# A change to a kernel

A Trainium2 kernel in raw Bass. Each change is traced through the code before it is run; then its result is given, and at the end why.

## The inputs

From the reference program:

~~~python
kernel_name = 'mk_macaron_d1_jaxref_r4_4d12ae'
~~~

The reference program's inputs, by name, type and shape:

~~~text
L0_attn_x: float32 [8, 1024, 256]
L0_attn_maa_x: float32 [256]
L0_attn_maa_w: float32 [256]
L0_attn_maa_k: float32 [256]
L0_attn_maa_v: float32 [256]
L0_attn_maa_r: float32 [256]
L0_attn_maa_g: float32 [256]
L0_attn_maa_w1: float32 [256, 160]
L0_attn_maa_w2: float32 [5, 32, 256]
L0_attn_Wr: float32 [256, 256]
L0_attn_Wk: float32 [256, 256]
L0_attn_Wv: float32 [256, 256]
L0_attn_Wo: float32 [256, 256]
L0_attn_gate_w1: float32 [256, 64]
L0_attn_gate_w2: float32 [64, 256]
L0_attn_time_decay: float32 [256]
L0_attn_decay_w1: float32 [256, 64]
L0_attn_decay_w2: float32 [64, 256]
L0_attn_u: float32 [4, 64]
L0_attn_ln_g: float32 [256]
L0_attn_ln_b: float32 [256]
L0_ffn_router_w: float32 [16, 256]
L0_ffn_router_b: float32 [16]
L0_ffn_w1: float32 [16, 256, 1024]
L0_ffn_b1: float32 [16, 1024]
L0_ffn_w2: float32 [16, 1024, 256]
L0_ffn_b2: float32 [16, 256]
~~~

## The kernel

This version passes the check below. Parts that the changes do not touch are left out, as marked.

~~~python
import concourse.bass as bass
from concourse import mybir
from contextlib import ExitStack
F32 = mybir.dt.float32
F32R = mybir.dt.float32r
U32 = mybir.dt.uint32
ALU = mybir.AluOpType
ACT = mybir.ActivationFunctionType
AX = mybir.AxisListType
P = 128
T = 8192
SEQ = 1024
D = 256
DC = D // P
E = 16
TOPK = 2
# ... lines 17 to 19 left out
NT = T // P
GQ = 4
NG = NT // GQ
GT = GQ * P
BS = 256
NB = CAP // BS
H = 4
N = 64
LEVELS = 7
# ... lines 29 to 48 left out
    def __init__(self, eng, sem, base=0):
        self.eng, self.sem, self.base, self.n = eng, sem, base, 0
# ... lines 51 to 96 left out
        def sb(name, shape, dt=F32):
            return ctx.enter_context(nc.sbuf_tensor(f"{tag}r_{name}", shape, dt))
        def ps(name, shape):
            return ctx.enter_context(nc.psum_tensor(f"{tag}r_{name}", shape, F32))
        def sem(name):
            return S.sem(f"{tag}_{name}")
        RING = 4
        XRING = 8
        xin = [sb(f"xin{u}", [P, GQ, D]) for u in range(XRING)]
        row = [sb(f"row{u}", [P, GQ, ROW]) for u in range(RING)]
# ... lines 107 to 134 left out
        scattered = [sem(f"scattered{u}") for u in range(RING)]
# ... lines 136 to 150 left out
        tiles = lambda g: slice(g * GQ, (g + 1) * GQ)
# ... lines 152 to 302 left out
                def prefix(g):
                    u = g % 2
                    pe.wait_ge(counts_ready, g + 1)
                    pe.wait_ge(seen_ready, g + 1)
                    pe.matmul(pC[u][:, :, :], S.before[:, :], cnt[u][:, :, :], start=True, stop=False)
                    for j in range(GQ - 1):
                        pe.matmul(pC[u][:, j + 1:, :], S.ones[:, :],
                                  cnt[u][:, j:j + 1, :].to_broadcast([P, GQ - 1 - j, E]), start=False, stop=False)
                    pe.matmul(pC[u][:, :, :], S.ones[:, :], seen[u][:, :].unsqueeze(1).to_broadcast([P, GQ, E]),
                              start=False, stop=True).then_inc(prefix_ready, 1)
# ... lines 313 to 339 left out
                def normalise(g):
                    u = g % 2
                    act.wait_ge(shift_ready, g + 1)
                    if g >= RING:
                        act.wait_ge(scattered[g % RING], g // RING * (16 * GQ * TOPK))
                    for q in range(GQ):
                        t = act.activation(row[g % RING][:, q, 0:D], xin[g % XRING][:, q, :], ACT.Identity,
                                           bias=shift[u][:, q:q + 1], scale=rstd[u][:, q:q + 1])
                    t.then_inc(xn_ready, 1)
# ... lines 349 to 383 left out
def experts(nc, S, tag):
    with ExitStack() as ctx:
        def sb(name, shape, dt=F32):
            return ctx.enter_context(nc.sbuf_tensor(f"{tag}e_{name}", shape, dt))
        def ps(name, shape):
            return ctx.enter_context(nc.psum_tensor(f"{tag}e_{name}", shape, F32))
        def sem(name):
            return S.sem(f"{tag}_{name}")
# ... lines 392 to 395 left out
        UNITS = CAP // BS
# ... lines 397 to 409 left out
        to = [sb(f"to{m}", [P, 2], U32) for m in range(UNITS)]
# ... lines 411 to 420 left out
        turned = sem("turned")
# ... lines 422 to 453 left out
        with nc.Block() as block:
# ... lines 455 to 634 left out
            def _(dve):
# ... lines 636 to 639 left out
                def split_x(i, u, m):
# ... lines 641 to 643 left out
                    ts = slice(m % 2 * BS, m % 2 * BS + BS)
# ... lines 645 to 665 left out
                def out(i, u, m):
# ... lines 667 to 677 left out
                    dve.tensor_tensor(ob[m][:, :, :], pO[:, banks, D:2 * D],
                                      b2[u][:, :].unsqueeze(1).to_broadcast([P, 2, D]), ALU.add).then_inc(out_part, 1)
                    dve.wait_ge(out_part, n + 1)
                    dve.tensor_tensor(ob[m][:, :, :], pO[:, banks, 0:D], ob[m][:, :, :],
                                      ALU.add).then_inc(out_ready, 1)
# ... lines 683 to 717 left out
def mix_and_route(nc, S):
    with ExitStack() as ctx:
        def sb(name, shape, dt=F32):
# ... lines 721 to 727 stand in the diff
        mv = sb("mv", [P, GQ, 2])
        rstd = [sb(f"rstd{u}", [P, GQ]) for u in range(2)]
        shift = [sb(f"shift{u}", [P, GQ]) for u in range(2)]
        xT = [sb(f"xT{u}", [P, DC, GT + 1]) for u in range(2)]
# ... lines 732 to 743 stand in the diff
        RP = [sb(f"RP{u}", [P, DC, GT]) for u in range(2)]
        KS = [sb(f"KS{u}", [P, DC, GT]) for u in range(2)]
        RU = sb("RU", [P, DC, GT])
        V = [sb(f"V{u}", [P, GQ, D]) for u in range(2)]
        G = [sb(f"G{u}", [P, GQ, D]) for u in range(2)]
        A = sb("A", [P, 2 * 2 * GQ, N])
        Af = sb("Af", [P, 2 * 2 * GQ, P])
        KR = sb("KR", [P, GQ, D])
        xn = KR
# ... lines 753 to 759 stand in the diff
        minus_half = sb("minus_half", [P, GQ * H])
        rvar = sb("rvar", [P, GQ * H])
        row = [sb(f"row{u}", [P, GQ, ROW]) for u in range(RING)]
        sidx = [sb(f"sidx{u}", [P, GQ, TOPK], U32) for u in range(RING)]
# ... lines 764 to 786 left out
        ch = sb("ch", [P, 8, DC])
        maa_w1 = sb("maa_w1", [P, DC, P + N])
        maa_w2 = sb("maa_w2", [P, D])
        maa_w2r = sb("maa_w2r", [N, D])
        Wr, Wk, Wv, Wo = (sb(n, [P, DC, D]) for n in ("Wr", "Wk", "Wv", "Wo"))
# ... lines 792 to 794 left out
        dgw2 = sb("dgw2", [P, D])
        ln_g = sb("ln_g", [P, D])
        ln_b = sb("ln_b", [P, D])
        PP = ctx.enter_context(nc.psum_tensor("m_PP", [P, 2, GT], F32))
# ... lines 799 to 803 left out
        STRIPS = [0, 4, 1, 2]
        REST = 3
# ... lines 806 to 815 left out
        x_loaded = [sem(f"x_loaded{u}") for u in range(XIN)]
        x_stored = [sem(f"x_stored{u}") for u in range(XOUT)]
# ... lines 818 to 824 left out
        rate_ready, w_ready, tot_done, rp_done, ks_done = (
            sem(n) for n in ("rate_ready", "w_ready", "tot_done", "rp_done", "ks_done"))
# ... lines 827 to 832 stand in the diff
        rshift_ready, rown_ready, row_ready, dif_ready, ex_ready, counts_ready, seen_ready = (
            sem(n) for n in ("rshift_ready", "rown_ready", "row_ready", "dif_ready", "ex_ready", "counts_ready",
# ... lines 835 to 837 left out
        scattered = [sem(f"scattered{u}") for u in range(RING)]
        in_grp, out_grp = (S.acc[a][0:T, :].rearrange("(g q p) d -> g p q d", p=P, q=GQ) for a in "ab")
        STEPS = range(-2, NG + 3)
        live = lambda g: 0 <= g < NG
        tiles = lambda g: slice(g * GQ, (g + 1) * GQ)
        KRT, IN, ROUTE, YG = "KRT", "IN", "ROUTE", "YG"
        turns, fills, roots, turn_of = {}, {}, {}, [0] * NBK
        for s in STEPS:
            for name, g in ((KRT, s - 1), (ROUTE, s - 2), (IN, s + 2), (YG, s - 1)):
                if live(g):
                    turns[name, g] = len(turns)
# ... lines 849 to 862 stand in the diff
                    turn_of[k] += 1
        def hold(eng, s, n):
            if n > 0:
                eng.wait_ge(s, n)
        def bank(name, g):
            return B[fills[name, g][0]]
        def filled(eng, name, g):
            if live(g):
                k, n = fills[name, g]
                eng.wait_ge(full[k], n + 1)
        def drained(eng, name, g):
            if live(g):
                k, n = fills[name, g]
                eng.wait_ge(free[k], n + 1)
        def drains(ins, name, g):
            ins.then_inc(free[fills[name, g][0]], 1)
        def turned(eng, name, g):
            if live(g):
                eng.wait_ge(pt_full, turns[name, g] + 1)
# ... lines 882 to 885 left out
            return g // 2 * 14 + g % 2 * 8
# ... lines 887 to 893 stand in the diff
        flat = lambda t: t[:, :, :].rearrange("p c t -> p (c t)")
# ... lines 895 to 898 left out
        with nc.Block() as block:
            @block.sync
            def _(sp):
                def load(g):
                    if live(g):
                        drained(sp, "O1", g - XIN)
                        sp.dma_start(xin[g % XIN][:, :, :], in_grp[g]).then_inc(x_loaded[g % XIN], 16)
                for g in range(3):
                    load(g)
                for dst, src in loads:
                    sp.dma_start(dst, src).then_inc(weights_loaded, 16)
# ... lines 910 to 912 left out
                for g in range(NG):
                    drained(sp, "O0", g)
                    drained(sp, "O1", g)
                    sp.dma_start(out_grp[g], xout[g % XOUT][:, :, :]).then_inc(x_stored[g % XOUT], 16)
                    load(g + XIN)
                for u in range(XOUT):
                    sp.wait_ge(x_stored[u], len(range(u, NG, XOUT)) * 16)
            @block.vector
            def _(dve):
# ... lines 922 to 932 left out
                def norm_in(g):
                    dve.wait_ge(x_loaded[g % XIN], g // XIN * 16 + 16)
# ... lines 935 to 953 left out
                def centre_wv():
# ... lines 955 to 960 left out
                    dve.tensor_tensor(by_head, by_head, wv_mean[:, :].unsqueeze(2).to_broadcast([P, DC * H, N]),
# ... lines 962 to 968 stand in the diff
                    filled(dve, "LG", g - 1)
                    for k in range(DC):
                        dve.scalar_tensor_tensor(out=xxx[:, k, :], in0=xx[:, k, :], scalar=ch[:, 0, k:k + 1],
                                                 in1=x[:, k, 1:GT + 1], op0=ALU.mult,
                                                 op1=ALU.add).then_inc(xxx_ready, 1)
                def mix_in(g, m):
                    f, k = mix_of(m)
                    filled(dve, f"M{m}", g)
                    hold(dve, mixed, g * 10 + m - TMP + 1)
# ... lines 978 to 989 stand in the diff
                        hold(dve, af_ready, g * 3)
                        hold(dve, prod_used, g * 7)
# ... lines 992 to 997 left out
                    to, frm = A[:, :, :], PP[:, :, :].rearrange("p h (a n) -> p (h a) n", n=N)
# ... lines 999 to 1007 left out
                def decay_right(g, l):
                    dve.wait_ge(prod_ready, g * 8 + l + 2)
                    if l == 0:
                        dve.wait_ge(w_ready, g + 1)
# ... lines 1012 to 1041 left out
                    dve.sem_inc(free[fills["U", g][0]], 1)
# ... lines 1043 to 1074 left out
                    drains(dve.tensor_tensor(logit[:, :, :], bank("L", g)[:, 0:GQ * E].rearrange("p (q e) -> p q e", e=E),
                                             S.rb[:, :].unsqueeze(1).to_broadcast([P, GQ, E]), ALU.add), "L", g)
# ... lines 1077 to 1114 left out
                def assign(g):
# ... lines 1116 to 1126 left out
                    if g >= RING:
                        dve.wait_ge(scattered[w], g // RING * (16 * GQ * TOPK))
# ... lines 1129 to 1151 left out
                def factors(g, l):
                    if live(g):
                        decay_right(g, l)
                        decay_left(g, l)
                def keep(g, n):
                    if live(g):
                        take(g, n)
# ... lines 1159 to 1171 stand in the diff
                        masks()
                        centre_wv()
                    factors(L, 1)
# ... lines 1175 to 1207 stand in the diff
                def totals(g):
                    pool.wait_ge(w_ready, g + 1)
                    for l in range(LEVELS):
# ... lines 1211 to 1217 left out
                        to = part_of[l + 1] if l + 1 < LEVELS else whole[g % 2]
                        pool.tensor_tensor(to[:, :], pieces(l)[:, :, 0], pieces(l)[:, :, 1],
                                           ALU.mult).then_inc(tot_done, 1)
                def mix_add(g, m):
                    f, k = mix_of(m)
                    drained(pool, f"M{m}", g)
                    filled(pool, last_use[f], g - 1)
                    pool.tensor_tensor(xf[f][:, k, :], tmp[m % TMP][:, :], xT[g % 2][:, k, 1:GT + 1],
                                       ALU.add).then_inc(mixed, 1)
                def root(g, m_, r_, h_, ready, done, part):
                    pool.wait_ge(ready, g + 1)
                    pool.tensor_scalar(r_[:, :], m_[:, :, 1], 1e-5, None, ALU.add).then_inc(root_part, 1)
# ... lines 1230 to 1234 left out
                def root_in(g):
                    hold(pool, xn_ready, g - 1)
                    root(g, mv, rstd[g % 2], shift[g % 2], mv_ready, shift_ready, roots[IN, g])
                def root_route(g):
                    hold(pool, rown_ready, g)
                    root(g, rmv, rrstd, rshift, rmv_ready, rshift_ready, roots[ROUTE, g])
                def root_spread(g):
# ... lines 1242 to 1254 stand in the diff
                def gate(g):
                    pool.wait_ge(y_ready, g * 2 + 2)
                    pool.wait_ge(gates_ready, g * 2 + 2)
                    pool.tensor_tensor(Y[:, :, :], Y[:, :, :], G[g % 2][:, :, :], ALU.mult).then_inc(yg_ready, 1)
                def scatter(g, qs):
# ... lines 1260 to 1263 left out
                    for q in qs:
                        if g * GQ + q < SLABS:
                            pool.wait_ge(S.emptied["b"][g * GQ + q], 16)
                        for k in range(TOPK):
                            pool.indirect_dma_start(
                                S.slots["b"][:, :], bass.IndirectOffsetOnAxis(ap=sidx[w][:, q, k:k + 1], axis=0),
                                row[w][:, q, :], None, bounds_check=E * CAP - 1,
                                oob_is_err=False).then_inc(scattered[w], 16)
# ... lines 1272 to 1279 left out
                for s in STEPS:
                    if s == -1:
                        pool.wait_ge(weights_loaded, 16 * len(loads))
# ... lines 1283 to 1309 stand in the diff
                    turned(act, name, g)
                    act.copy(to, PT[:, :, :]).then_inc(pt_free, 1)
# ... lines 1312 to 1317 stand in the diff
                    turned(act, IN, g - 1)
                    filled(act, "U", g - 3)
                    for q in range(GQ):
                        t = act.activation(xn[:, q, :], xin[g % XIN][:, q, :], ACT.Identity,
                                           bias=shift[g % 2][:, q:q + 1], scale=rstd[g % 2][:, q:q + 1])
                    t.then_inc(xn_ready, 1)
                def arrived(g):
                    hold(act, mixed, (g - 1) * 10)
                    hold(act, xxx_ready, (g - 1) * 2)
                    if g == 0:
                        act.wait_ge(cleared, 1)
                    if g % 2:
                        untied(act, IN, g - 1)
                        act.copy(xT[1][:, :, 0:1], xT[0][:, :, GT:GT + 1])
                    untie(IN, g, xT[g % 2][:, :, 1:GT + 1])
                def normalise_route(g):
                    w = g % RING
                    act.wait_ge(rshift_ready, g + 1)
                    if g >= RING:
                        act.wait_ge(scattered[w], g // RING * (16 * GQ * TOPK))
# ... lines 1338 to 1341 left out
                def outputs(g):
                    hold(act, yr_ready, g)
                    turned(act, YG, g - 1)
                    for h in range(2):
                        filled(act, f"Y{h}", g)
                        src = bank(f"Y{h}", g)[:, :].rearrange("p (a n) -> p a n", n=N)
                        at = lambda t: heads(t).rearrange("p (a h) n -> p a h n", h=2)[:, :, h, :]
                        act.copy(at(Y), src).then_inc(y_ready, 1)
                        drains(act.activation(at(Y2), src, ACT.Square), f"Y{h}", g)
                def low(g):
# ... lines 1352 to 1364 stand in the diff
                        filled(act, f"K{k}", g)
                        drains(act.copy(KS[g % 2][:, k, :], bank(f"K{k}", g)[:, :]), f"K{k}", g)
                def queries(g):
                    filled(act, "Y1", g - 2)
                    hold(act, prod_ready, (g - 1) * 8 + 1)
                    for k in range(DC):
                        filled(act, f"R{k}", g)
# ... lines 1372 to 1390 stand in the diff
                    act.activation(wl[:, :], wl[:, :], ACT.Exp).then_inc(rate_ready, 1)
                    act.wait_ge(rate_ready, g + 1)
# ... lines 1393 to 1404 stand in the diff
                def shares(g):
                    act.wait_ge(dif_ready, g + 1)
                    act.activation(ex[g % 2][:, :], dif[g % 2][:, :], ACT.Exp).then_inc(ex_ready, 1)
                for s in STEPS:
                    L, F, X, K, R = s, s + 1, s + 2, s - 1, s - 2
                    if s == -1:
                        act.wait_ge(weights_loaded, 16 * len(loads))
                    if live(K):
                        key_rows(K)
                    if live(F):
# ... lines 1415 to 1449 stand in the diff
                    k, n = fills[name, g]
                    hold(pe, free[k], n)
                    return B[k]
                def fills_up(ins, name, g):
                    ins.then_inc(full[fills[name, g][0]], 1)
                def level(g, n):
                    ks, rp = KS[g % 2], RP[g % 2] if n else RU
                    if n == 0:
                        for name in ("K0", "K1", "R0", "R1"):
                            drained(pe, name, g)
# ... lines 1460 to 1466 left out
                    for r in range(2):
                        for q in range(GQ):
                            to = slice((r * GQ + q) * N, (r * GQ + q + 1) * N)
                            for c in range(2 if n < 7 else 1):
                                ts = slice(q * P + c * N, q * P + c * N + N)
                                ss = ts if n < 7 else slice(q * P + N, q * P + P)
                                for h in range(2):
                                    rows = slice(h * N, h * N + N)
# ... lines 1475 to 1488 left out
                def turn_in(g):
                    pe.wait_ge(xn_ready, g + 1)
                    turn(IN, g, lambda q, k: xn[:, q, k * P:(k + 1) * P], by_channel)
# ... lines 1492 to 1494 left out
                def turn_out(g):
                    pe.wait_ge(yr_ready, g + 1)
                    turn(YG, g, lambda q, k: Y2[:, q, k * P:(k + 1) * P], by_channel)
                def updates(g):
                    untied(pe, KRT, g)
                    drained(pe, "V0", g)
                    drained(pe, "V1", g)
# ... lines 1502 to 1509 left out
                def inside(g):
                    pe.wait_ge(af_ready, g * 3 + 3)
                    for h in range(2):
                        b = fill(f"Y{h}", g)
                        for q in range(GQ):
                            for r in range(2):
                                cs = slice(r * P + h * N, r * P + h * N + N)
                                t = pe.matmul(b[:, q * P + r * N:q * P + r * N + N], Af[:, h * 8 + r * GQ + q, :],
                                              V[g % 2][:, q, cs], start=(q == 0 and r == 0), stop=False,
                                              skip_group_check=True)
                    t.then_inc(av_done, 1)
# ... lines 1521 to 1551 stand in the diff
                    b = {name: fill(name, g) for name in ("DW", "GW")}
                    for k in range(DC):
                        for name, w, f, o in (("DW", dw1, 0, 0), ("GW", gw1, 4, N)):
# ... lines 1555 to 1557 left out
                def project(g, name, w, f):
                    pe.wait_ge(mixed, g * 10 + mixes[f])
                    for a in range(DC):
                        b = fill(f"{name}{a}", g)
# ... lines 1562 to 1573 stand in the diff
                        pe.wait_ge(wv_centred, 1)
                    for a in range(2):
                        b = fill(f"V{a}", g)
                        for q in range(2):
                            for k in range(DC):
                                ts = slice((2 * a + q) * P, (2 * a + q + 1) * P)
# ... lines 1580 to 1593 stand in the diff
                        b = fill(f"O{a}", g)
                        for q in range(2):
                            for k in range(DC):
                                ts = slice((2 * a + q) * P, (2 * a + q + 1) * P)
# ... lines 1598 to 1608 left out
                def prefix(g):
                    u = g % 2
                    pe.wait_ge(counts_ready, g + 1)
                    pe.wait_ge(seen_ready, g + 1)
                    b = fill("C", g)[:, 0:GQ * E].rearrange("p (q e) -> p q e", e=E)
                    pe.matmul(b, S.before[:, :], cnt[u][:, :, :], start=True, stop=False)
                    for j in range(GQ - 1):
                        pe.matmul(b[:, j + 1:, :], S.ones[:, :],
                                  cnt[u][:, j:j + 1, :].to_broadcast([P, GQ - 1 - j, E]), start=False, stop=False)
                    fills_up(pe.matmul(b, S.ones[:, :], seen[u][:, :].unsqueeze(1).to_broadcast([P, GQ, E]),
                                       start=False, stop=True), "C", g)
                for s in STEPS:
                    if s == -2:
                        pe.wait_ge(weights_loaded, 16 * len(loads))
                    L, F, X, K, R = s, s + 1, s + 2, s - 1, s - 2
                    if live(L):
                        level(L, 0)
# ... lines 1626 to 1679 stand in the diff
        self.slots, self.acc, self.emptied = {}, {}, {}
    def sem(self, name):
        s = self.nc.alloc_semaphore(name=name)
        self.stage_sems.append(s)
        return s
# ... lines 1685 to 1697 left out
def program(nc, x, rwT, rb, w1, b1T, w2, b2, chvec, maa_w1, maa_w2, Wr, Wk, Wv, Wo, gw1, gw2, dw1, dw2,
            ln_g, ln_b, out):
    with ExitStack() as ctx:
        S = Shared(nc, ctx)
        def sb(name, shape, dt=F32):
            return ctx.enter_context(nc.sbuf_tensor(name, shape, dt))
        S.var_ready = S.sem("var_ready")
        S.rstd_ready = S.sem("rstd_ready")
        S.passed = S.sem("passed")
        S.spare_zeroed = S.sem("spare_zeroed")
        for a in "ab":
            S.emptied[a] = [S.sem(f"emptied_{a}{j}") for j in range(SLABS)]
        S.n_roots = {"a": 0}
        S.x, S.w1, S.w2, S.out = x, w1, w2, out
# ... lines 1712 to 1715 left out
        S.empty = sb("empty", [P, SLABS, ROW])
        S.spare = sb("spare", [P, SLABS], U32)
        S.token = sb("token", [P, NT], U32)
        S.b1 = sb("b1", [P, E * FC])
        S.b2 = b2
        S.rb = sb("rb", [P, E])
        S.rwT = sb("rwT", [P, DC, E])
        S.eps = sb("eps", [P, 2])
        S.ident = sb("ident", [P, P])
        S.before = sb("before", [P, P])
        S.ones = sb("ones", [P, P])
        S.iota_i = sb("iota_i", [P, E], mybir.dt.int32)
        S.iota_f = sb("iota_f", [P, E])
        rows = lambda w: w.rearrange("(c p) n -> p c n", p=P)
        S.loads = [(S.b1[:, :], b1T), (S.rb[:, :], rb.partition_broadcast(P)), (S.rwT[:, :, :], rows(rwT))]
        S.mix_weights = (chvec, rows(maa_w1), maa_w2, [rows(w) for w in (Wr, Wk, Wv, Wo)], rows(gw1), gw2,
                         rows(dw1), dw2, ln_g, ln_b)
# ... lines 1733 to 1775 left out
~~~

## The check

Each version is built for the chip and then run in the instruction-level simulator with its race detector on. The run must end, and the outputs must be finite and agree with the reference within bounds. A version can fail by a data race, a semaphore race, a deadlock, NaN or inf, wrong values, a read of memory that it has not written, or a refusal by the build. The simulator fills memory that was never written with NaN and refuses most reads of bytes that still belong to an earlier tile. The race detector takes semaphore waits and drains, with what follows from them, as order. Queue order serves between TensorE's matmuls and transposes, except in the row-tile case below; on another engine it does not order a compute instruction's write after an earlier compute instruction's read, whatever the distance. It also counts as data races, when nothing orders them, two engines on one PSUM bank and 32-partition quadrant, reads included; two matmuls from different row tiles of one tiling mode into one bank and quadrant; and two Pool instructions in which different Q7 cores both read or both write the same 16 partitions, the cores being counted from each operand's start partition. A wait on an engine's compute instruction covers its earlier compute instructions. Most reads of SBUF or PSUM bytes last written under another tensor's name are refused, padding included.

## Change 1, to the kernel above

~~~diff
--- before.py
+++ after.py
@@ -721,7 +721,7 @@
             return ctx.enter_context(nc.sbuf_tensor(f"m_{name}", shape, dt))
         def sem(name):
             return S.sem(f"m_{name}")
-        XIN, XOUT, RING = 4, 3, 4
+        XIN, XOUT, RING = 4, 3, 3
         xin = [sb(f"xin{u}", [P, GQ, D]) for u in range(XIN)]
         xout = [sb(f"xout{u}", [P, GQ, D]) for u in range(XOUT)]
         st = sb("st", [P, GQ, 6])
@@ -732,12 +732,12 @@
         xx = sb("xx", [P, DC, GT])
         xxx = sb("xxx", [P, DC, GT])
         lora = sb("lora", [P, GT])
-        lorag = sb("lorag", [N, GT])
+        lorag = sb("lorag", [N, GT // 2])
         TMP = 3
         tmp = [sb(f"tmp{j}", [P, GT]) for j in range(TMP)]
         xf = [sb(f"xf{f}", [P, DC, GT]) for f in range(5)]
-        twg = sb("twg", [P, GT])
-        wl = xx[:, :, :].rearrange("p c t -> p (c t)")
+        twg = [sb(f"twg{u}", [P, GT]) for u in range(2)]
+        wl = sb("wl", [P, DC * GT])
         W = sb("W", [P, DC * GT])
         part_of = [W] + [sb(f"tot{l}", [P, DC * GT >> l]) for l in range(1, LEVELS)]
         whole = [sb(f"whole{u}", [P, DC * GQ]) for u in range(2)]
@@ -753,7 +753,7 @@
         St = sb("St", [P, 2 * GQ, 2, N])
         Y = sb("Y", [P, GQ, D])
         Y2 = sb("Y2", [P, GQ, D])
-        Gb = sb("Gb", [P, GQ, D])
+        Gb = KR
         ygT = sb("ygT", [P, DC, GT])
         var = sb("var", [P, GQ * H])
         mvar = sb("mvar", [P, GQ * H])
@@ -827,6 +827,7 @@
         prod_ready, prod_used, af_ready, av_done = (sem(n) for n in ("prod_ready", "prod_used", "af_ready", "av_done"))
         state_done, y_ready, gates_ready, yg_ready, yr_ready = (
             sem(n) for n in ("state_done", "y_ready", "gates_ready", "yg_ready", "yr_ready"))
+        rest_half = sem("rest_half")
         pt_full, pt_free = sem("pt_full"), sem("pt_free")
         full = [sem(f"full{k}") for k in range(NBK)]
         free = [sem(f"free{k}") for k in range(NBK)]
@@ -849,14 +850,15 @@
             for name, g in ((ROUTE, s - 2), (IN, s + 2)):
                 if live(g):
                     roots[name, g] = 3 * len(roots) + 3
-            order = [("M8", s + 1, 0), ("M9", s + 1, 3), ("DW", s + 1, 1), ("GW", s + 1, 2),
-                     ("U", s - 1, 0), ("K0", s + 1, 3), ("K1", s + 1, 1),
-                     ("Y0", s - 1, 2), ("Y1", s - 1, 3), ("WA", s + 1, 1), ("WB", s + 1, 0),
-                     ("L", s - 2, 1), ("R0", s + 1, 0), ("R1", s + 1, 2),
-                     ("V0", s + 1, 3), ("V1", s + 1, 0), ("C", s - 2, 2),
-                     ("LA", s + 2, 1), ("LG", s + 2, 3),
-                     ("O0", s - 1, 0), ("O1", s - 1, 2), ("G0", s + 1, 1), ("G1", s + 1, 3)]
-            order += [(f"M{m}", s + 2, (0, 2, 1, 3)[m % 4]) for m in range(8)]
+            order = [("DW", s + 1, 0), ("GW", s + 1, 1), ("M4", s + 1, 2), ("M5", s + 1, 3),
+                     ("U", s - 1, 0), ("M6", s + 1, 2), ("M7", s + 1, 3),
+                     ("WA", s + 1, 1), ("G0", s, 2), ("K0", s + 1, 3), ("K1", s + 1, 0),
+                     ("WB", s + 1, 1), ("G1", s, 2), ("Y0", s - 1, 3), ("Y1", s - 1, 0),
+                     ("M8", s + 1, 1), ("M9", s + 1, 2), ("V0", s + 1, 1), ("V1", s + 1, 2),
+                     ("L", s - 2, 3), ("R0", s + 1, 0), ("R1", s + 1, 1),
+                     ("LA", s + 2, 2), ("LG", s + 2, 0), ("C", s - 2, 1),
+                     ("M0", s + 2, 2), ("M1", s + 2, 3), ("O0", s - 1, 0), ("O1", s - 1, 1),
+                     ("M2", s + 2, 2), ("M3", s + 2, 3)]
             for name, g, k in order:
                 if live(g):
                     fills[name, g] = (k, turn_of[k])
@@ -887,7 +889,7 @@
         def chunks(g):
             return GQ if g % 2 == 0 else GQ - 1
         def mix_of(m):
-            return (STRIPS[m % 4], m // 4) if m < 8 else (REST, m - 8)
+            return (STRIPS[m // 4 * 2 + m % 2], m // 2 % 2) if m < 8 else (REST, m - 8)
         last_use = {0: "DW", 4: "GW", 1: "K1", 2: "V1", 3: "R1"}
         mixes = {f: 1 + max(m for m in range(10) if mix_of(m)[0] == f) for f in range(5)}
         heads = lambda t: t[:, :, :].rearrange("p q (h n) -> p (q h) n", n=N)
@@ -962,7 +964,7 @@
                                       ALU.subtract).then_inc(wv_centred, 1)
                 def differences(g):
                     untied(dve, IN, g)
-                    hold(dve, w_ready, g)
+                    drained(dve, "M9", g - 1)
                     x = xT[g % 2]
                     c(dve.tensor_tensor(xx[:, :, :], x[:, :, 0:GT], x[:, :, 1:GT + 1], ALU.subtract))
                     c.settle()
@@ -978,12 +980,12 @@
                     drains(dve.scalar_tensor_tensor(out=tmp[m % TMP][:, :], in0=bank(f"M{m}", g)[:, :],
                                                     scalar=ch[:, 1 + f, k:k + 1], in1=xx[:, k, :],
                                                     op0=ALU.add, op1=ALU.mult), f"M{m}", g)
-                def clamp(g):
+                def clamp(g, k):
+                    name = ("WA", "WB")[k]
                     hold(dve, w_ready, g)
-                    for k, name in enumerate(("WA", "WB")):
-                        filled(dve, name, g)
-                        drains(dve.tensor_scalar(wl[:, k * GT:(k + 1) * GT], bank(name, g)[:, :], ch[:, 6, k:k + 1],
-                                                 10.0, ALU.add, ALU.min), name, g)
+                    filled(dve, name, g)
+                    drains(dve.tensor_scalar(wl[:, k * GT:(k + 1) * GT], bank(name, g)[:, :], ch[:, 6, k:k + 1],
+                                             10.0, ALU.add, ALU.min), name, g)
                 def take(g, n):
                     dve.wait_ge(prod_ready, g * 8 + n + 1)
                     if n == 0:
@@ -1159,13 +1161,16 @@
                 for s in STEPS:
                     L, F, X, K, R, Z = s, s + 1, s + 2, s - 1, s - 2, s - 3
                     keep(L, 0)
-                    if live(F):
-                        for m in range(8, 10):
-                            mix_in(F, m)
                     if live(R):
                         norm_route(R)
+                    if live(F):
+                        for m in range(4, 6):
+                            mix_in(F, m)
                     factors(L, 0)
                     keep(L, 1)
+                    if live(F):
+                        for m in range(6, 8):
+                            mix_in(F, m)
                     if live(X):
                         norm_in(X)
                     if s == -2:
@@ -1175,33 +1180,41 @@
                     keep(L, 2)
                     if live(K):
                         state(K)
+                    if live(F):
+                        clamp(F, 0)
                     factors(L, 2)
                     keep(L, 3)
                     if live(F):
-                        clamp(F)
+                        clamp(F, 1)
                     if live(Z):
                         assign(Z)
                     factors(L, 3)
                     keep(L, 4)
-                    if live(R):
-                        choose(R)
+                    if live(F):
+                        for m in range(8, 10):
+                            mix_in(F, m)
+                    if live(X):
+                        differences(X)
                     factors(L, 4)
                     keep(L, 5)
                     if live(K):
                         spread(K)
-                    if live(X):
-                        differences(X)
+                    if live(R):
+                        choose(R)
                     factors(L, 5)
                     keep(L, 6)
                     if live(K):
                         gated(K)
+                    factors(L, 6)
                     if live(R):
                         places(R)
-                    factors(L, 6)
+                    if live(X):
+                        for m in range(2):
+                            mix_in(X, m)
                     if live(K):
                         add_out(K)
                     if live(X):
-                        for m in range(8):
+                        for m in range(2, 4):
                             mix_in(X, m)
             @block.gpsimd
             def _(pool):
@@ -1242,13 +1255,15 @@
                     pool.wait_ge(var_ready, g + 1)
                     hold(pool, yr_ready, g)
                     pool.tensor_tensor(rvar[:, :], mvar[:, :], minus_half[:, :], ALU.pow).then_inc(rvar_ready, 1)
-                def gates(g):
+                def shift_gates(g):
                     drained(pool, "G0", g)
                     drained(pool, "G1", g)
+                    filled(pool, "U", g)
+                    turned(pool, IN, g + 3)
                     hold(pool, yr_ready, g)
-                    hold(pool, yg_ready, g)
                     pool.tensor_tensor(Gb[:, :, :], G[g % 2][:, :, :], ln_b[:, :].unsqueeze(1).to_broadcast([P, GQ, D]),
                                        ALU.mult).then_inc(gates_ready, 1)
+                def scale_gates(g):
                     pool.tensor_tensor(G[g % 2][:, :, :], G[g % 2][:, :, :],
                                        ln_g[:, :].unsqueeze(1).to_broadcast([P, GQ, D]),
                                        ALU.mult).then_inc(gates_ready, 1)
@@ -1283,27 +1298,34 @@
                     L, F, X, K, R, Z = s, s + 1, s + 2, s - 1, s - 2, s - 3
                     if live(L):
                         totals(L)
+                    if live(R):
+                        root_route(R)
+                    if live(F):
+                        for m in range(4, 6):
+                            mix_add(F, m)
+                    if live(F):
+                        for m in range(6, 8):
+                            mix_add(F, m)
+                    if live(X):
+                        root_in(X)
+                    if live(K):
+                        shift_gates(K)
+                        scale_gates(K)
+                    if live(Z):
+                        scatter(Z, (0, 1))
                     if live(F):
                         for m in range(8, 10):
                             mix_add(F, m)
-                    if live(R):
-                        root_route(R)
-                    if live(X):
-                        root_in(X)
-                    if live(K):
-                        gates(K)
-                    if live(Z):
-                        scatter(Z, (0, 1))
                     if live(K):
                         gate(K)
                         root_spread(K)
                     if live(Z):
                         scatter(Z, (2, 3))
                     if live(X):
-                        for m in range(8):
+                        for m in range(4):
                             mix_add(X, m)
                 for u in range(RING):
-                    pool.wait_ge(scattered[u], NG // RING * 16 * GQ * TOPK)
+                    pool.wait_ge(scattered[u], len(range(u, NG, RING)) * 16 * GQ * TOPK)
             @block.scalar
             def _(act):
                 def untie(name, g, to):
@@ -1312,6 +1334,7 @@
                 def key_rows(g):
                     filled(act, "U", g - 1)
                     turned(act, IN, g + 2)
+                    hold(act, yr_ready, g)
                     untie(KRT, g, KR[:, :, :].rearrange("p (a q) d -> p a (q d)", a=2))
                 def normalise(g):
                     act.wait_ge(shift_ready, g + 1)
@@ -1352,13 +1375,13 @@
                     filled(act, "M9", g - 1)
                     for name, to in (("LA", lora[:, :]), ("LG", lorag[:, :])):
                         filled(act, name, g)
-                        drains(act.activation(to, bank(name, g)[0:to.shape[0], :], ACT.Tanh), name, g)
+                        drains(act.activation(to, bank(name, g)[0:to.shape[0], 0:to.shape[1]], ACT.Tanh), name, g)
                 def narrow(g):
-                    filled(act, "WB", g - 1)
-                    filled(act, "G1", g - 1)
+                    filled(act, "WB", g - 2)
+                    filled(act, "G1", g - 2)
                     for name, rows in (("DW", slice(0, N)), ("GW", slice(N, P))):
                         filled(act, name, g)
-                        drains(act.activation(twg[rows, :], bank(name, g)[rows, :], ACT.Tanh), name, g)
+                        drains(act.activation(twg[g % 2][rows, :], bank(name, g)[rows, :], ACT.Tanh), name, g)
                 def keys(g):
                     turned(act, KRT, g - 2)
                     for k in range(DC):
@@ -1372,19 +1395,19 @@
                         act.copy(RP[g % 2][:, k, :], bank(f"R{k}", g)[:, :])
                         drains(act.activation(RU[:, k, :], bank(f"R{k}", g)[:, :], ACT.Identity,
                                               scale=ch[:, 7, k:k + 1]), f"R{k}", g)
-                def rows_out(name, t, g):
-                    for a in range(2):
-                        filled(act, f"{name}{a}", g)
-                        drains(act.copy(t[g % 2][:, 2 * a:2 * a + 2, :],
-                                        bank(f"{name}{a}", g)[:, :].rearrange("p (q d) -> p q d", d=D)),
-                               f"{name}{a}", g)
+                def rows_out(name, a, t, g):
+                    filled(act, f"{name}{a}", g)
+                    drains(act.copy(t[g % 2][:, 2 * a:2 * a + 2, :],
+                                    bank(f"{name}{a}", g)[:, :].rearrange("p (q d) -> p q d", d=D)),
+                           f"{name}{a}", g)
                 def values(g):
                     hold(act, av_done, g - 1)
                     filled(act, "U", g - 2)
-                    rows_out("V", V, g)
-                def gates(g):
+                    for a in range(2):
+                        rows_out("V", a, V, g)
+                def gates(g, a):
                     hold(act, yg_ready, g - 1)
-                    rows_out("G", G, g)
+                    rows_out("G", a, G, g)
                 def decays(g):
                     drained(act, "WA", g)
                     drained(act, "WB", g)
@@ -1393,12 +1416,13 @@
                     for s in (rp_done, ks_done, tot_done):
                         hold(act, s, (g - 1) * 7 + 1)
                     act.activation(W[:, :], wl[:, :], ACT.Exp, scale=-1.0).then_inc(w_ready, 1)
-                def assemble(g):
+                def assemble_left(g):
                     act.wait_ge(prod_ready, g * 8 + 8)
                     hold(act, av_done, g)
                     if g == 0:
                         act.wait_ge(cleared, 1)
                     act.copy(Af[0:N, :, N:P], PP[0:N, :, :].rearrange("p h (a n) -> p (h a) n", n=N)).then_inc(af_ready, 1)
+                def assemble(g):
                     act.wait_ge(prod_used, g * 7 + 7)
                     act.copy(Af[0:N, :, 0:N], A[0:N, :, :]).then_inc(af_ready, 1)
                     act.copy(Af[N:P, :, N:P], A[N:P, :, :]).then_inc(af_ready, 1)
@@ -1415,35 +1439,38 @@
                         narrow(F)
                     if live(R):
                         normalise_route(R)
+                    if live(L):
+                        gates(L, 0)
                     if live(F):
                         keys(F)
+                    if live(X):
+                        normalise(X)
                     if live(R):
                         filled(act, "O1", K - 1)
                         untie(ROUTE, R, xTr[:, :, :])
+                    if live(L):
+                        gates(L, 1)
                     if live(X):
-                        normalise(X)
+                        arrived(X)
                     if live(F):
                         decays(F)
                     if live(K):
                         outputs(K)
                     if live(F):
+                        values(F)
                         queries(F)
-                    if live(X):
-                        arrived(X)
                     if live(R):
                         shares(R)
-                    if live(F):
-                        values(F)
                     if live(X):
                         low(X)
+                    if live(L):
+                        assemble_left(L)
                     if live(K):
                         filled(act, "O1", K - 1)
                         filled(act, "L", R)
                         untie(YG, K, ygT[:, :, :])
                     if live(L):
                         assemble(L)
-                    if live(F):
-                        gates(F)
             @block.tensor
             def _(pe):
                 def fill(name, g):
@@ -1521,31 +1548,50 @@
                 def across(g):
                     pe.wait_ge(rp_done, g * 7 + 7)
                     hold(pe, state_done, states(g) + 2 * (GQ - 1))
-                    for h in range(2):
-                        rows = slice(h * N, h * N + N)
-                        for q in range(GQ):
-                            for r in range(2):
+                    for q in range(GQ):
+                        for r in range(2):
+                            for h in range(2):
+                                rows = slice(h * N, h * N + N)
                                 t = pe.matmul(bank(f"Y{h}", g)[:, q * P + r * N:q * P + r * N + N],
                                               RP[g % 2][rows, r, q * P:(q + 1) * P], St[rows, g % 2 * GQ + q, r, :],
                                               start=False, stop=(q == GQ - 1 and r == 1), skip_group_check=True)
-                        fills_up(t, f"Y{h}", g)
+                                if q == GQ - 1 and r == 1:
+                                    fills_up(t, f"Y{h}", g)
                 def low(g):
                     pe.wait_ge(xxx_ready, g * 2 + 2)
-                    for name, o, n in (("LA", 0, P), ("LG", P, N)):
-                        b = fill(name, g)
-                        for k in range(DC):
-                            t = pe.matmul(b[0:n, :], maa_w1[:, k, o:o + n], xxx[:, k, :], start=(k == 0), stop=(k == 1))
-                        fills_up(t, name, g)
+                    b = fill("LA", g)
+                    for k in range(DC):
+                        t = pe.matmul(b[:, :], maa_w1[:, k, 0:P], xxx[:, k, :], start=(k == 0), stop=(k == 1))
+                    fills_up(t, "LA", g)
+                    b = fill("LG", g)
+                    for k in range(DC):
+                        for a in range(2):
+                            t = pe.matmul(b[32 * a:32 * a + 32, 0:GT // 2], maa_w1[:, k, P + 32 * a:P + 32 * a + 32],
+                                          xxx[:, k, a * GT // 2:(a + 1) * GT // 2], start=(k == 0), stop=(k == 1),
+                                          tile_position=(0, 32 * a), skip_group_check=True)
+                    fills_up(t, "LG", g)
                 def mixes_of(g, ms):
+                    drained(pe, "LA", g)
                     for m in ms:
                         f, k = mix_of(m)
-                        j = m % 4 if m < 8 else m - 8
-                        drained(pe, "LA" if m < 8 else "LG", g)
+                        j = STRIPS.index(f)
                         b = fill(f"M{m}", g)
-                        src, w = (lora, maa_w2) if m < 8 else (lorag, maa_w2r)
-                        fills_up(pe.matmul(b[:, :], w[32 * j:32 * j + 32, k * P:(k + 1) * P],
-                                           src[32 * j:32 * j + 32, :], start=True, stop=True,
+                        fills_up(pe.matmul(b[:, :], maa_w2[32 * j:32 * j + 32, k * P:(k + 1) * P],
+                                           lora[32 * j:32 * j + 32, :], start=True, stop=True,
                                            tile_position=(32 * j, 0)), f"M{m}", g)
+                def mixes_of_rest(g):
+                    drained(pe, "LG", g)
+                    for a in range(2):
+                        for k in range(DC):
+                            j = k ^ a
+                            b = bank(f"M{8 + k}", g) if a else fill(f"M{8 + k}", g)
+                            t = pe.matmul(b[:, j * GT // 2:(j + 1) * GT // 2], maa_w2r[32 * j:32 * j + 32, k * P:(k + 1) * P],
+                                          lorag[32 * j:32 * j + 32, :], start=True, stop=True, tile_position=(32 * j, 0))
+                            if a:
+                                fills_up(t, f"M{8 + k}", g)
+                            else:
+                                t.then_inc(rest_half, 1)
+                        pe.wait_ge(rest_half, g * 2 + 2)
                 def narrow(g):
                     pe.wait_ge(mixed, g * 10 + mixes[0])
                     pe.wait_ge(mixed, g * 10 + mixes[4])
@@ -1562,12 +1608,12 @@
                         for k in range(DC):
                             t = pe.matmul(b[:, :], w[:, k, a * P:(a + 1) * P], xf[f][:, k, :], start=(k == 0), stop=(k == 1))
                         fills_up(t, f"{name}{a}", g)
-                def rates(g):
+                def rate(g, k):
+                    name = ("WA", "WB")[k]
                     drained(pe, "DW", g)
-                    for k, name in enumerate(("WA", "WB")):
-                        b = fill(name, g)
-                        fills_up(pe.matmul(b[:, :], dgw2[0:N, k * P:(k + 1) * P], twg[0:N, :], start=True, stop=True),
-                                 name, g)
+                    b = fill(name, g)
+                    fills_up(pe.matmul(b[:, :], dgw2[0:N, k * P:(k + 1) * P], twg[g % 2][0:N, :], start=True, stop=True),
+                             name, g)
                 def values(g):
                     pe.wait_ge(mixed, g * 10 + mixes[2])
                     if g == 0:
@@ -1580,14 +1626,13 @@
                                 t = pe.matmul(b[:, q * D:(q + 1) * D], xf[2][:, k, ts], Wv[:, k, :],
                                               start=(k == 0), stop=(k == 1))
                         fills_up(t, f"V{a}", g)
-                def gates(g):
+                def gates(g, a):
                     drained(pe, "GW", g)
-                    for a in range(2):
-                        b = fill(f"G{a}", g)
-                        for q in range(2):
-                            ts = slice((2 * a + q) * P, (2 * a + q + 1) * P)
-                            t = pe.matmul(b[:, q * D:(q + 1) * D], twg[N:P, ts], dgw2[N:P, :], start=True, stop=True)
-                        fills_up(t, f"G{a}", g)
+                    b = fill(f"G{a}", g)
+                    for q in range(2):
+                        ts = slice((2 * a + q) * P, (2 * a + q + 1) * P)
+                        t = pe.matmul(b[:, q * D:(q + 1) * D], twg[g % 2][N:P, ts], dgw2[N:P, :], start=True, stop=True)
+                    fills_up(t, f"G{a}", g)
                 def output(g):
                     untied(pe, YG, g)
                     for a in range(2):
@@ -1626,54 +1671,62 @@
                     if live(K):
                         turn_keys(K)
                     if live(F):
-                        mixes_of(F, range(8, 10))
                         narrow(F)
+                        mixes_of(F, range(4, 6))
                     if live(L):
                         level(L, 1)
                     if live(K):
                         updates(K)
                     if live(F):
-                        project(F, "K", Wk, 1)
+                        mixes_of(F, range(6, 8))
                     if live(L):
                         level(L, 2)
-                    if live(K):
-                        inside(K)
                     if live(F):
-                        rates(F)
+                        rate(F, 0)
+                    if live(L):
+                        gates(L, 0)
+                    if live(F):
+                        project(F, "K", Wk, 1)
                     if live(R):
                         turn_route(R)
                     if live(L):
                         level(L, 3)
+                    if live(F):
+                        rate(F, 1)
+                    if live(L):
+                        gates(L, 1)
+                    if live(X):
+                        turn_in(X)
+                    if live(K):
+                        inside(K)
+                    if live(L):
+                        level(L, 4)
                     if live(K):
                         across(K)
+                    if live(F):
+                        mixes_of_rest(F)
+                        values(F)
+                    if live(L):
+                        level(L, 5)
                     if live(R):
                         logits(R)
-                    if live(L):
-                        level(L, 4)
                     if live(F):
                         project(F, "R", Wr, 3)
-                    if live(X):
-                        turn_in(X)
-                    if live(L):
-                        level(L, 5)
-                    if live(F):
-                        values(F)
-                    if live(R):
-                        prefix(R)
                     if live(L):
                         level(L, 6)
                     if live(X):
                         low(X)
+                    if live(R):
+                        prefix(R)
+                    if live(L):
+                        level(L, 7)
+                    if live(X):
+                        mixes_of(X, range(0, 2))
                     if live(K):
                         turn_out(K)
-                    if live(L):
-                        level(L, 7)
-                    if live(K):
                         output(K)
-                    if live(F):
-                        gates(F)
                     if live(X):
-                        mixes_of(X, range(8))
+                        mixes_of(X, range(2, 4))
 class Shared:
     def __init__(self, nc, ctx):
         self.nc, self.ctx, self.stage_sems = nc, ctx, []
~~~

### Trace

1. Hunks in order.
- `RING` 4→3: `row`, `sidx`, `scattered`.
- `lorag` becomes [N, 256].
- `twg` is doubled; `wl` gets its own tensor instead of aliasing `xx`.
- `Gb = KR`, so `KR`, `xn` and `Gb` share bytes.
- New semaphore `rest_half`.
- New bank `order` for B[0..3].
- New `mix_of`.
- `differences`: `w_ready` wait replaced by `drained(dve, "M9", g - 1)`.
- `clamp` split by k; vector loop reordered.
- Pool `gates` split, with new waits and the `yg_ready` wait dropped; Pool loop reordered; final `scattered` count.
- `key_rows` gains a `yr_ready` wait; `low` reads 256 columns of LG; `narrow` waits on g-2.
- `rows_out`, `gates` and `assemble` split; scalar loop reordered.
- Tensor: `across` puts h innermost; `low` computes LG as two column tiles; new `mixes_of_rest`; `rate` and `gates` split; loop reordered.

2. Does the `order` list match the tensor program? The tensor loop fills DW, GW, M4, M5, U, M6, M7, WA, G0, K0, K1, WB, G1, Y0, Y1, M8, M9, V0, V1, L, R0, R1, LA, LG, C, M0, M1, O0, O1, M2, M3. That is the list, entry for entry. Pairs filled together sit in different banks: Y0/Y1 in 3/0, M8/M9 in 1/2, DW/GW in 0/1.

3. `mix_of` by hand: m=0,1 give (0,0),(4,0); m=2,3 give (0,1),(4,1); m=4,5 give (1,0),(2,0); m=6,7 give (1,1),(2,1). So `mixes` = {0:3, 4:4, 1:7, 2:8, 3:10}. Pool adds run m=0..3 in step g-2 and m=4..9 in step g-1, all before m=0 of g+1, so `mixed` still counts g*10+m+1. Consecutive mixes use strips j=0,1 (banks 2,3) and j=2,3 (banks 2,3). Reuse of a bank passes through `fill`'s `free` wait.

4. Ring of 3. NG=16, so slot 0 holds groups 0,3,…,15: 6·128=768, and slots 1 and 2 give 640, as `len(range(u, NG, RING))` says. For g=3 the wait is 128 on slot 0, the full scatter of group 0. Can it block? `normalise_route(R)` in step s needs the scatter of s-5, issued in step s-2. `assign(Z)` needs that of s-6. Both lie in the past.

5. New `low`, LG. Tile a writes partitions 32a..32a+31, columns 0:256, from weight columns `P + 32 * a` onward and tokens of half a. The two groups are in quadrants 0 and 1 of one bank. The Trainium skill, "PSUM — Partial Sum Buffer", states that groups in different quadrants of a bank are independent, so both may carry `start=True`. The column position 32a equals the output's start partition. Values: the old code read strip j=k of `lorag` with `w[32j:32j+32, kP:…]` over all tokens, which yields the same product for both k only if the strips duplicate the weights. The N=64 width for one 32-wide remainder fits that, but the loads of `maa_w1` and `maa_w2r` are left out.

6. `mixes_of_rest`. a=0: k=0,j=0 writes M8 columns 0:256 from row tile 0; k=1,j=1 writes M9 columns 256:512 from row tile 1. These are different banks. `rest_half` reaches 2g+2 after both, and the wait precedes a=1: k=0,j=1 into M8 256:512, k=1,j=0 into M9 0:256. Cross-tile writes to one bank are therefore separated by `pe.wait_ge(rest_half, g * 2 + 2)`. The second `start=True` clears bits only, and nothing accumulates. Strip j carries token half j into columns half j. `values` next takes banks 1 and 2 behind `free` waits.

7. `across`. Y0 always takes rows 0:64 and Y1 rows 64:128, in separate banks. The preceding `inside` matmuls into those banks use full 128 rows, another tiling mode. Each `full` increment sits on that bank's last matmul. Is `start=False` safe? No other fill enters banks 3 and 0 between `inside` and `across`.

8. The alias `KR`/`xn`/`Gb`, per step s with K=s-1, X=s+2.
- `key_rows(K)` writes after `filled U, g-1`, `turned IN, g+2` and `yr_ready >= g`. The reader of `Gb` is in left-out lines (`gated`); the wait on `yr_ready` in the old Pool code marks it as the release.
- `normalise(X)` writes after `filled(act, "U", g - 3)`, which is U(K).
- `shift_gates(K)` writes after U(K) and `turned(pool, IN, g + 3)`, which is IN(X), the last read of `xn`.
- `normalise(X+1)` follows `key_rows(K+1)`, which held `yr_ready >= K+1`. For g=16 and beyond no writer is live.
- Cycle? `turn_in(X)` needs `xn_ready`, from `normalise`, needing `root_in(X)`, which precedes `shift_gates` on Pool. No loop forms.

9. `scale_gates` overwrites `G` right after `shift_gates` reads it, both on Pool with no wait between. The old `gates` had the identical pair, which alone closes nothing. Both operands start at partition 0, so each Q7 core touches the same 16 partitions in both. The stated detector rule still does not order a write after a read by queue; the diff shows no wait removed or added at this point. The dropped `yg_ready` wait is implied: `yr_ready >= g` follows `gate(g-1)`, since `yg_ready` feeds `gated`. This pair is an open, small risk.

10. `xx`. `differences(X)` overwrites after `mix_in(F, 9)`, whose increment `drained M9, g-1` awaits, covering earlier vector reads. `wl`: `clamp` holds `w_ready >= g`, the last read of `wl` by `decays(g-1)`.

11. `twg[g % 2]`. The last readers for g-2 are WB(g-2) and G1(g-2); G1(g-2) is filled in step g-2, and `narrow(g)` runs in step g-1. Both waits are present. `G[g % 2]` written by scalar `gates(L)` holds `yg_ready >= g-1`, set by `gate(g-2)` one step earlier.

12. Deadlock in mid-step. Tensor `values(F)` needs `mixed` 8, done early, and M8/M9 drained by the vector engine after `keep(L, 4)`, which needs `level(L, 4)`, already issued. `mix_in(F,8)` needs `mixed >= 10g+6`, met before `shift_gates`. K0 in bank 3 waits M7, K1 waits U drained in `state(K)`, which follows `keep(L, 2)`. M8 in bank 1 waits `clamp(F, 1)`; M9 waits scalar `gates(L, 1)`. L in bank 3 waits `outputs(K)`, after `decays(F)`, whose holds need level 1 of L. `project R` needs `mixed` 10, on Pool before `gate(K)`. `mix_add` m=8 needs R1 of g-1, from the previous step. `differences(X)` needs `arrived(X)`, which needs `mixed >= (g-1)*10`, ten adds of L. O0 waits LG drained by `low(X)`; O1 waits C drained in `places(R)`, before `add_out`. Every wait resolves.

13. `xT[g % 2]` overwrite in `arrived(g)`: (g-1)*10 covers all adds of g-2. `assemble_left(L)` needs level 7 and `av_done`, both issued before `turn_out`.

14. Space per partition: `twg` +2048, `wl` +4096, `lorag` −1024, `Gb` −4096, one `row` slot −4·ROW·4, over 4096, and one `sidx` slot −32. The total falls.

15. No certain fault appears. The riskiest new accesses are the three-way sharing of `KR`, closed by `turned(pool, IN, g + 3)` and `hold(act, yr_ready, g)`, and the cross-tile writes closed by the `rest_half` wait. Unseen loads and vector bodies leave room for a race or a wrong value. The forecast is a pass.

Verdict before the run: it passes the check (chance of passing: 66 in 100).

### Result

The version passed the check. It also gave the right result on a Trainium2 chip.

## Why change 1 passed

A near version failed with a data race:

~~~text
PsumBankConflict: PSUM bank conflict (core 0): PE WRITE(m_B1) and the earlier PE WRITE(m_B1) both use PSUM bank 5, partitions 0-31, and nothing orders them: the earlier instruction is PE instruction #5561 and engine PE is only synchronized with PE instructions through #5552. PSUM collision: two Tensor Engine matmuls from different row tiles (stationary operands at SBUF partitions 0 and 32, tiling mode 32x128) write the same PSUM bank quadrant (partitions 0-127 and 0-127) without ordering. The PE array runs different row tiles of one tiling mode concurrently; on trn2 this is NRT error 1004 (PSUM_COLLISION) at 4 or more fp32 columns per matmul and silently wrong sums at 1-2 columns.
[cut]
~~~

From that version to this one:

~~~diff
--- before.py
+++ after.py
@@ -828,4 +828,5 @@
         state_done, y_ready, gates_ready, yg_ready, yr_ready = (
             sem(n) for n in ("state_done", "y_ready", "gates_ready", "yg_ready", "yr_ready"))
+        rest_half = sem("rest_half")
         pt_full, pt_free = sem("pt_full"), sem("pt_free")
         full = [sem(f"full{k}") for k in range(NBK)]
@@ -964,4 +965,5 @@
                 def differences(g):
                     untied(dve, IN, g)
+                    drained(dve, "M9", g - 1)
                     x = xT[g % 2]
                     c(dve.tensor_tensor(xx[:, :, :], x[:, :, 0:GT], x[:, :, 1:GT + 1], ALU.subtract))
@@ -1588,4 +1590,7 @@
                             if a:
                                 fills_up(t, f"M{8 + k}", g)
+                            else:
+                                t.then_inc(rest_half, 1)
+                        pe.wait_ge(rest_half, g * 2 + 2)
                 def narrow(g):
                     pe.wait_ge(mixed, g * 10 + mixes[0])
~~~

The easiest place to break is the new `mixes_of_rest`. With `j = k ^ a`, each of M8 and M9 is written twice, from two row tiles: M8 by `tile_position=(0, 0)` at a=0 and by `(32, 0)` at a=1, M9 the other way round. Within one a the two matmuls go to different banks, M8 in B[1] and M9 in B[2]. Across a they share a bank on all 128 partitions.

The deciding rule stands in the message and in the Trainium skill, "PSUM — Partial Sum Buffer": different row tiles may not write one bank at once, and software must order them. The two agree.

Both a=0 matmuls carry `t.then_inc(rest_half, 1)`, so the count reaches 2g+2 only when both have completed, and `pe.wait_ge(rest_half, g * 2 + 2)` holds the a=1 pair until then.

The near version lacks the semaphore, the increments and the wait; it also lacks `drained(dve, "M9", g - 1)` in `differences`, a vector-engine wait that does not order the two writes of one bank within a group. Its message names two PE writes to `m_B1`, stationary operands at partitions 0 and 32, tiling mode 32x128, output partitions 0-127: likely the two writes of M8, #5561 being the a=0 one. The old `mixes_of` wrote each bank with one matmul behind `fill`'s `free` wait, so it needed no such line. The passing version also gave the right result on a chip; no chip run of the near version is shown.

The trace in hindsight. Step 6 decided it: both cross-tile writes were found and closed with the `rest_half` wait.

Step 13 holds: `assemble_left(L)` needs level 7 of L and the `av_done` of `inside(K)`, and the tensor loop issues both before `turn_out(K)`. 

Steps 5, 8, 9, 12 and 14 rested on left-out lines: the `maa_w1` and `maa_w2r` loads, `gated`, `state`, `places`, and `ROW`. The run settles, for the checker, step 5's duplicated strips, step 9's open Pool pair and step 12's schedule.

To carry over. When a change splits one matmul into pieces with different row `tile_position` values in one tiling mode, list which pieces land in the same PSUM bank and quadrant, and look for a completion increment and a tensor-engine wait, or an explicit drain, between them; queue order does not serve across row tiles of one tiling mode.
